# A change to a kernel

A Trainium2 kernel in raw Bass. Each change is traced through the code before it is run; then its result is given, and at the end why.

## The inputs

The reference program's inputs, by name, type and shape:

~~~text
L0_attn_hidden_states: float32 [8, 256, 256]
L0_attn_Wq: float32 [2048, 256]
L0_attn_Wk: float32 [2048, 256]
L0_attn_Wv: float32 [4096, 256]
L0_attn_Wo: float32 [256, 4096]
L0_attn_Wq_conv: float32 [2048, 128, 4]
L0_attn_bq_conv: float32 [2048]
L0_attn_Wk_conv: float32 [2048, 128, 4]
L0_attn_bk_conv: float32 [2048]
L0_attn_Wg: float32 [16, 256]
L0_attn_bg: float32 [16]
L0_attn_Wb: float32 [16, 256]
L0_attn_bb: float32 [16]
L0_ffn_gate_w: float32 [256, 7]
L0_ffn_expert_bias: float32 [7]
L0_ffn_shared_w1: float32 [1, 256, 256]
L0_ffn_shared_w2: float32 [1, 128, 256]
L0_ffn_routed_w1: float32 [7, 256, 256]
L0_ffn_routed_w2: float32 [7, 128, 256]
L1_attn_w_qkv: float32 [768, 256]
L1_attn_w_swiglu: float32 [2048, 256]
L1_attn_w_out: float32 [256, 1024]
L1_ffn_gate_w: float32 [8, 256]
L1_ffn_w1: float32 [8, 176, 256]
L1_ffn_w2: float32 [8, 176, 256]
L1_ffn_w3: float32 [8, 256, 176]
L1_ffn_sw1: float32 [352, 256]
L1_ffn_sw2: float32 [352, 256]
L1_ffn_sw3: float32 [256, 352]
L2_attn_wq: float32 [256, 256]
L2_attn_bq: float32 [256]
L2_attn_wk: float32 [256, 256]
L2_attn_bk: float32 [256]
L2_attn_wv: float32 [256, 256]
L2_attn_bv: float32 [256]
L2_attn_wo: float32 [256, 256]
L2_attn_bo: float32 [256]
L2_ffn_Wsh_up: float32 [2, 256, 128]
L2_ffn_Wsh_down: float32 [2, 128, 256]
L2_ffn_Wrt_up: float32 [16, 256, 128]
L2_ffn_Wrt_down: float32 [16, 128, 256]
L2_ffn_W_router: float32 [256, 16]
L3_attn_Wq: float32 [16, 256]
L3_attn_Wk: float32 [16, 256]
L3_attn_Wog: float32 [256, 256]
L3_attn_Wig: float32 [256, 256]
L3_attn_g_weight: float32 [256]
L3_ffn_W_router: float32 [8, 256]
L3_ffn_W_sgate: float32 [1, 256]
L3_ffn_Ws_gate_up: float32 [256, 1408]
L3_ffn_Ws_down: float32 [704, 256]
L3_ffn_We_gate_up: float32 [8, 256, 352]
L3_ffn_We_down: float32 [8, 176, 256]
~~~

## The kernel

This version passes the check below. Parts that the changes do not touch are left out, as marked.

~~~python
import concourse.bass as bass
from concourse import mybir
from contextlib import ExitStack
F32 = mybir.dt.float32
F32R = mybir.dt.float32r
BF16 = mybir.dt.bfloat16
I32 = mybir.dt.int32
F16 = mybir.dt.float16
ACT = mybir.ActivationFunctionType
ALU = mybir.AluOpType
AX = mybir.AxisListType
P = 128
B, S, D = 8, 256, 256
T = B * S
NT = T // P
KC = D // P
W = 512
NW = T // W
# ... lines 19 to 22 left out
L1_E, L1_I, L1_IS = 8, 176, 352
# ... lines 24 to 34 left out
PIECE = HEAD_COLS // PIECES
# ... lines 36 to 40 left out
NH, HD = 32, 8
# ... lines 42 to 45 left out
GK, GC = 16, 32
# ... lines 47 to 52 left out
        self.J, self.comb, self.E = J, comb, E
        self.act, self.gated, self.scale = act, gated, scale
        self.ncomb = comb[1] - comb[0]
        self.cols = (2 if gated else 1) * KC * P + D
class Sparse:
    def __init__(self, E, F, J, pre, act, gated, router):
        self.E, self.F, self.J, self.pre, self.act, self.gated, self.router = E, F, J, pre, act, gated, router
        self.ups = 2 if gated else 1
        self.cols = self.ups * KC * P + D
        self.HC = 2 if F > P else 1
        self.hid = F // self.HC
        self.piece = 608 if gated else 512
        self.per = 2 if gated else 1
        self.ecols = self.piece * self.per
        self.base = J * self.cols
        self.width = self.base + E * self.ecols
        self.pieces = J + E * self.per
        self.blocks = (2 * T + E * (P - 1)) // P
        self.steps = NW * J
        self.early = pre * J
# ... lines 73 to 78 stand in the diff
    def __init__(self, kind, name, before, tailed):
        self.kind, self.name = kind, name
        self.f = FFNS[name] if kind == 'ffn' else None
        self.m = MOES[name] if kind == 'moe' else None
        self.tailed, self.next = tailed, None
        (self.pieces, self.steps, self.prods, self.ln, self.tr, self.l0, self.moe, self.added, self.blocks, self.xd, self.gates) = before
# ... lines 85 to 88 left out
MOES = {
# ... lines 90 to 94 left out
RAW_SLOTS, RAW_COLS = 4, 768
MOEW = max(_m.width for _m in MOES.values())
MAXB = max(_m.blocks for _m in MOES.values())
# ... lines 98 to 103 stand in the diff
def build(nc, d, out):
    with ExitStack() as ctx:
# ... lines 106 to 110 left out
        class Region:
            def __init__(self, lo, hi):
                self.hi, self.at = hi, lo
            def put(self, name, shape, dt=F32):
                t = nc.alloc_sbuf_tensor_at(name, shape, dt, offset=self.at)
                self.at += size_of(shape, dt)
                assert self.at <= self.hi, (name, self.at - self.hi)
                return t
        main = Region(-(-nc.sbuf_base // 64) * 64, nc.sbuf_usable_end)
        X = main.put('X', [P, NT, D])
        XTH = main.put('XTH', [P, KC, T], F32R)
        xtl = main.at
        XTL = main.put('XTL', [P, KC, T], F32R)
        RAW = main.put('RAW', [P, RAW_SLOTS, RAW_COLS])
        IDZ = main.put('IDZ', [P, S])
        TAB = main.put('TAB', [P, 2, P])
# ... lines 127 to 135 stand in the diff
        ST6 = main.put('ST6', [P, NT, 6])
        MV = main.put('MV', [P, NT, 2])
        VE = main.put('VE', [P, 2 * NT])
        SD = main.put('SD', [P, 2 * NT])
        NB = main.put('NB', [P, NT])
# ... lines 141 to 147 stand in the diff
        SGT = main.put('SGT', [P, NT])
        POSI = main.put('POSI', [P, 2 * NT], I32)
        IDX = main.put('IDX', [P, NBP], I32)
        EBI = main.put('EBI', [1, NBP], I32)
        xn0 = main.at
        XN = main.put('XN', [P, NT, D])
        a0, a1 = main.at, nc.sbuf_usable_end
# ... lines 155 to 167 left out
        r = Region(xn0, a0)
        GS = r.put('GS', [P, 2, W])
# ... lines 170 to 176 stand in the diff
        SHL = r.put('SHL', [P, 2, W], F32R)
        xn3 = r.at
        XNR = r.put('XNR', [P, GROUP, D])
        MXG = Region(xn3, a0).put('MXG', [P, XGS, D])
        r = Region(a0, a1)
# ... lines 182 to 212 stand in the diff
        SG = r.put('SG', [112, T])
        SQ = r.put('SQ', [112, T])
# ... lines 215 to 223 left out
        PL = r.put('PL', [P, 2, TRI], F32R)
# ... lines 225 to 314 left out
        bank = [ctx.enter_context(nc.psum_tensor(f'bank{i}', [P, W], F32)) for i in range(8)]
# ... lines 316 to 322 left out
        consts = sem('consts')
        raw_in = [sem(f'raw_in{i}') for i in range(RAW_SLOTS)]
        w_hi = sem('w_hi')
# ... lines 326 to 330 left out
        logits, lg_sb, lg_turned = sem('logits'), sem('lg_sb'), sem('lg_turned')
        l0_in, l0_out, l0_score, l0_comb = (sem(n) for n in ('l0_in', 'l0_out', 'l0_score', 'l0_comb'))
        shared_done = sem('shared_done')
        r_logits, routed, r_exp, r_prefix, r_hot, r_hot_read = (sem(n) for n in (
# ... lines 335 to 339 left out
        b_turned, b_xhi, b_xlo, b_up, b_act, b_hid, b_hturned, b_hhi, b_hlo, b_down, b_kept = (sem(n) for n in (
# ... lines 341 to 375 left out
        for s in STAGES:
            kind, _, name = s.partition(':')
            tailed = len(stages) and stages[-1].kind == 'moe' and kind in ('moe', 'attn2')
# ... lines 379 to 418 left out
        step = Steps()
        def f32(ap):
            return ap.bitcast(F32)
        def mm3(o, lhs, rhs, start, stop):
            (lh, ll), (rh, rl) = lhs, rhs
            nc.tensor.matmul(o, lh, rh, start=start, stop=False)
            nc.tensor.matmul(o, lh, rl, start=False, stop=False)
            return nc.tensor.matmul(o, ll, rh, start=False, stop=stop)
        def xt(k, lo, n):
            return XTH[:, k, bass.ds(lo, n)], XTL[:, k, bass.ds(lo, n)]
        RING = (6, 7, 4, 5)
        TURN_BANKS = (6, 7, 2, 3)
        HALF = NT // 2
        def tiles_of(g):
            return range(GROUP * g, GROUP * (g + 1)), slice(GROUP * g, GROUP * (g + 1))
# ... lines 434 to 441 stand in the diff
            if st.tailed:
                dve.wait_ge(x_done, st.xd - NT + GROUP * (g + 1))
# ... lines 444 to 449 left out
            nc.vector.tensor_scalar(VE[:, part], MV[:, part, 1], LN_EPS, None, ALU.add).then_inc(ln_var, 1)
        def front_root(act, st, g):
            act.wait_ge(ln_var, GROUPS * st.ln + g + 1)
            nc.scalar.activation(SD[:, tiles_of(g)[1]], VE[:, tiles_of(g)[1]], ACT.Sqrt).then_inc(ln_sd, 1)
        def front_deviations(dve, st, g):
            part = tiles_of(g)[1]
            dve.wait_ge(ln_sd, GROUPS * st.ln + g + 1)
            step(nc.vector.reciprocal(RS[:, part], SD[:, part]))
            nc.vector.scalar_tensor_tensor(NB[:, part], MV[:, part, 0], -1.0, RS[:, part], ALU.mult, ALU.mult).then_inc(ln_rs, 1)
        def front_norm(act, st, g):
# ... lines 460 to 464 left out
            for t in tiles_of(g)[0]:
                nc.scalar.activation(rows_of(st, t), X[:, t, :], ACT.Identity, bias=NB[:, t:t + 1],
                                     scale=RS[:, t:t + 1]).then_inc(xn_ready, 1)
# ... lines 468 to 471 left out
        def front_turn(pe, st, p):
            banks = banks_of(st)
            pe.wait_ge(xn_ready, st.ln * NT + 2 * p + 2)
            if p >= len(banks):
                pe.wait_ge(xt_lo, st.tr * HALF + p - len(banks) + 1)
            turn_pair(bank[banks[p % len(banks)]], XNR if st.tailed else XN, p, GROUP if st.tailed else NT)
        def front_high(act, st, p):
            banks = banks_of(st)
            pair_high(act, bank[banks[p % len(banks)]], st.tr, p)
        def front_low(dve, st, p):
            banks = banks_of(st)
            pair_low(dve, bank[banks[p % len(banks)]], st.tr, p)
        def front_vector(dve, st):
            for g in range(GROUPS + 2):
# ... lines 486 to 488 left out
                    front_deviations(dve, st, g - 1)
                if g >= 2 and st.kind != 'attn1':
# ... lines 491 to 515 stand in the diff
                    last = nc.tensor.transpose(o[:, (2 * k + q) * P:(2 * k + q + 1) * P],
                                               src[:, (2 * p + q) % slots, k * P:(k + 1) * P], ID)
            last.then_inc(turned, 1)
        def pair_high(act, o, n, p):
            act.wait_ge(turned, n * HALF + p + 1)
            nc.scalar.activation(XTH[:, :, p * 2 * P:(p + 1) * 2 * P], o[:, :].rearrange('p (k t) -> p k t', k=KC),
                                 ACT.Copy).then_inc(xt_hi, 1)
        def pair_low(dve, o, n, p):
            dve.wait_ge(xt_hi, n * HALF + p + 1)
            part = slice(p * 2 * P, (p + 1) * 2 * P)
            nc.vector.tensor_tensor(XTL[:, :, part], o[:, :].rearrange('p (k t) -> p k t', k=KC), f32(XTH[:, :, part]),
                                    ALU.subtract).then_inc(xt_lo, 1)
        def turn_tensor(pe, n, src, ready, before):
            for p in range(HALF):
                pe.wait_ge(ready, before + 2 * p + 2)
                if p >= len(RING):
                    pe.wait_ge(xt_lo, n * HALF + p - len(RING) + 1)
# ... lines 533 to 536 left out
        def turn_vector(dve, n):
            for p in range(HALF):
                pair_low(dve, bank[RING[p % len(RING)]], n, p)
# ... lines 540 to 546 stand in the diff
            act.wait_ge(logits, 4 * st.l0 + s + 1)
            if st.l0 or s:
                act.wait_ge(lg_turned, 4 * st.l0 + s)
            nc.scalar.activation(LGF[0:st.f.E, :], o[0:st.f.E, :], ACT.Copy).then_inc(lg_sb, 1)
        def logits_turned(pe, st, o, s):
            E = st.f.E
            pe.wait_ge(lg_sb, 4 * st.l0 + s + 1)
# ... lines 554 to 645 left out
        def up_tensor(pe, st, j, a, tok, before=None):
# ... lines 647 to 668 left out
            def down(j):
                pe.wait_ge(h_ready, before + (j + 1))
                down_tensor(st, j, j % 2, j == j0, False)
# ... lines 672 to 740 left out
        def ffn_tensor(pe, st):
            if st.name == 'L0':
                front_tensor(pe, st)
                route0_tensor(pe, st)
                def up(n):
                    up_tensor(pe, st, 0, n % 2, n * W).then_inc(up_done, 1)
                def down(n):
                    pe.wait_ge(h_ready, st.steps + n + 1)
                    if n:
                        pe.wait_ge(shared_done, NW * st.l0 + n)
                    down_tensor(st, 0, n % 2, True, True)
# ... lines 752 to 779 left out
        def ffn_vector(dve, st):
            if st.name == 'L0':
                front_vector(dve, st)
                route0_vector(dve, st)
                def hidden(n):
                    dve.wait_ge(act_done, st.steps + n + 1)
                    nc.vector.tensor_tensor(HF[:, n % 2, :], GS[:, n % 2, :], bank[2 + n % 2][:, :], ALU.mult).then_inc(h_done, 1)
                    if n >= 2:
                        dve.wait_ge(down_done, st.steps + n - 1)
                    dve.wait_ge(hh_done, st.steps + n + 1)
                    nc.vector.tensor_tensor(HL[:, n % 2, :], HF[:, n % 2, :], f32(HH[:, n % 2, :]), ALU.subtract).then_inc(h_ready, 1)
# ... lines 791 to 800 left out
                dve.wait_ge(shared_done, NW * (st.l0 + 1))
# ... lines 802 to 804 left out
        LOGIT, COUNT = 4, 5
        INDEX_COL = 256
        X_BANK, UP_BANK, TURNED_BANK, DOWN_BANK = (2, 4), (0, 1), (3, 6), (5, 7)
        def slots_of(st, e_major, E):
# ... lines 809 to 819 stand in the diff
            if w == 0:
                pe.wait_ge(w_ready, st.pieces + j + 1)
            for u in range(m.ups):
                for k in range(KC):
                    col = j * m.cols + (u * KC + k) * P
                    last = mm3(bank[2 * u + s % 2][:, :], (MWH[:, col:col + P], MWL[:, col:col + P]), xt(k, w * W, W),
                               k == 0, k == KC - 1)
            last.then_inc(up_done, 1)
        def shared_down(pe, st, s):
# ... lines 829 to 834 left out
            for u in range(W // P):
                hid = slice(u * P, (u + 1) * P)
# ... lines 837 to 840 left out
        def moe_prefix(pe, st):
            n = st.m.E * NT
            counted = MB[:, 0:st.m.E, :].rearrange('p e t -> p (e t)')
            pe.wait_ge(routed, 4 * st.moe + 2)
            nc.tensor.matmul(bank[COUNT][:, 0:n], TRB[:, 0, :], counted, start=True, stop=True)
            nc.tensor.matmul(bank[COUNT][:, 256:256 + n], TRB[:, 1, :], counted, start=True, stop=True).then_inc(r_prefix, 1)
        def moe_inverse(pe, st, c):
            chunks = 2 * NT // CHUNK
            pe.wait_ge(r_hot, chunks * st.moe + c + 1)
            for i in range(CHUNK):
                last = nc.tensor.matmul(bank[LOGIT][:, INDEX_COL:INDEX_COL + NBP], BHOT[:, c % 2, i, :], AHOT[:, c % 2, i, :],
                                        start=c == 0 and i == 0, stop=c == chunks - 1 and i == CHUNK - 1)
            last.then_inc(r_hot_read, 1)
        def moe_tensor(pe, st):
            m = st.m
            F2 = m.ups * m.F
# ... lines 857 to 875 stand in the diff
                if b >= 2:
                    pe.wait_ge(b_xlo, n - 1)
# ... lines 878 to 881 left out
            def up(b, col):
                n = st.blocks + b
                pe.wait_ge(b_xlo, n + 1)
                if b >= 2:
                    pe.wait_ge(b_hid, n - 1)
# ... lines 887 to 893 stand in the diff
                n = st.blocks + b
                pe.wait_ge(b_hid, n + 1)
                if b >= 2:
# ... lines 897 to 903 stand in the diff
                pe.wait_ge(b_hlo, n + 1)
                if b >= 2:
# ... lines 906 to 942 stand in the diff
            some = EBI[0:1, b:min(b + CHUNK, m.blocks)]
            _, values = nc.values_load_multi_w_load_instructions(
# ... lines 945 to 947 left out
        def shared_scalar(act, st, s):
# ... lines 949 to 955 left out
            nc.scalar.activation(SHH[:, a, :], SGS[:, a, :], ACT.Copy).then_inc(hh_done, 1)
        def piece_of(m, j):
            return (j * m.cols, m.cols) if j < m.J else (m.base + (j - m.J) * m.piece, m.piece)
        def pieces_by(m, s):
            return m.pieces if s == m.early else max(min(m.J, 4), -(-m.pieces * s // m.early))
        def pieces_high(act, st, lo, hi):
            for j in range(lo, hi):
                n = st.pieces + j
                at_, cols = piece_of(st.m, j)
                act.wait_ge(raw_in[n % RAW_SLOTS], 16 * (n // RAW_SLOTS + 1))
                nc.scalar.activation(MWH[:, at_:at_ + cols], RAW[:, n % RAW_SLOTS, 0:cols], ACT.Copy).then_inc(w_hi, 1)
        def moe_scalar(act, st):
# ... lines 968 to 1018 stand in the diff
                            front_store(act, nx, g)
# ... lines 1020 to 1033 left out
        def moe_shift(dve, st):
            E = st.m.E
            lg = bank[LOGIT][:, 0:256].rearrange('p (t e) -> p t e', e=16)[:, :, 0:E]
            dve.wait_ge(r_logits, HALF * (st.moe + 1))
            step(nc.vector.tensor_reduce(MS[:, 0, :], lg, AX.X, ALU.max))
            nc.vector.tensor_tensor(ML1[:, :, 0:E], lg, MS[:, 0, :].unsqueeze(2).to_broadcast([P, NT, E]), ALU.subtract).then_inc(routed, 1)
        def moe_first(dve, st):
            E = st.m.E
            me = ME[:, :, 0:E]
# ... lines 1043 to 1049 stand in the diff
            step(nc.vector.scalar_tensor_tensor(MT[:, :, 0:E], MM[:, 0, :, 0:E], -4.0, ME[:, :, 0:E], ALU.mult, ALU.add))
            moe_best(st, 1)
            nc.vector.tensor_tensor(MB[:, 0:E, :].rearrange('p e t -> p t e'), MM[:, 0, :, 0:E], MM[:, 1, :, 0:E], ALU.add).then_inc(routed, 1)
        def moe_places(dve, st):
# ... lines 1054 to 1060 stand in the diff
            step(nc.vector.tensor_tensor(some, SCN[:, 0:E, NT - 1:NT].to_broadcast([P, E, NT]),
                                         M128[:, :].unsqueeze(1).to_broadcast([P, E, NT]), ALU.is_gt))
            step(nc.vector.tensor_reduce(NBL[:, 0:E], some, AX.X, ALU.add))
            step(nc.vector.tensor_tensor_scan(CBE[:, 0:E], ONE16[:, 0:E], NBL[:, 0:E], 0.0, ALU.mult, ALU.add))
            step(nc.vector.tensor_tensor(EBE[:, 0:E], CBE[:, 0:E], NBL[:, 0:E], ALU.subtract))
            step(nc.vector.tensor_tensor(SCN[:, 0:E, :], SCN[:, 0:E, :], totals, ALU.subtract))
# ... lines 1067 to 1099 stand in the diff
        def shared_vector(dve, st, s):
            a = s % 2
# ... lines 1102 to 1105 left out
            nc.vector.tensor_tensor(SHL[:, a, :], SGS[:, a, :], f32(SHH[:, a, :]), ALU.subtract).then_inc(h_ready, 1)
# ... lines 1107 to 1119 left out
        def combine(dve, st, t):
# ... lines 1121 to 1124 left out
            for c in range(2):
                i = 2 * n + c
                dve.wait_ge(y_in[n % (YGS // 2)], 32 * (n // (YGS // 2) + 1))
# ... lines 1128 to 1132 left out
        def moe_vector(dve, st):
            m = st.m
            if not st.tailed:
# ... lines 1136 to 1216 stand in the diff
            pool.wait_ge(xn_out, 16 * GROUPS * (st.moe + 1))
            pool.wait_ge(routed, 4 * st.moe + 4)
# ... lines 1219 to 1227 left out
            for t in range(NT):
                if t >= YGS // 2:
                    pool.wait_ge(x_done, st.xd + t - YGS // 2 + 1)
# ... lines 1231 to 1665 left out
                def values(h):
                    if h >= 0 and h % HPC == 0:
                        pe.wait_ge(v_put, at(nc.tensor, b, 2, h // HPC + 1))
                        if prev:
                            pe.wait_ge(o_norm, at(nc.tensor, b, 2, h // HPC - 1))
                    pe.wait_ge(s_copied, n0 + (h + 1))
                    c, g, j, a = h % NH // HPC, h % NH // HPG, h % HPG, h % RING2
                    o = bank[(2, 6)[c]][32 * (g % 4):32 * (g % 4) + 32, 0:S]
                    for t, (all_q, cols) in enumerate(((slice(0, S), slice(0, S)), (slice(P, S), slice(S, TRI)))):
                        last = nc.tensor.matmul(o[:, all_q], VX[:, t, g, j, :], PT[:, a, cols], start=t == 0 and j == 0,
                                                stop=t == 1 and j == HPG - 1)
                    last.then_inc(s_pv, 1)
# ... lines 1678 to 1732 left out
            def values(b):
                act.wait_ge(proj_done, at(nc.scalar, b, 3, 2))
                for c in range(KC):
                    nc.scalar.activation(VT[:, c, :], bank[1][:, c * S:(c + 1) * S], ACT.Identity, bias=ABIAS[:, 2, c:c + 1]).then_inc(v_plus, 1)
# ... lines 1737 to 2085 left out
        def _(pool):
            for st in stages:
# ... lines 2088 to 2101 left out
                if st.kind == 'ffn':
                    if st.name == 'L0':
                        pool.dma_start(SEL[:, 0:st.f.ncomb * P], d['selL0']).then_inc(sel_in, 16)
                    cols = st.f.cols
# ... lines 2106 to 2140 left out
                if st.kind == 'attn3':
                    attn3_scalar(act, st)
# ... lines 2143 to 2157 stand in the diff
                    dve.wait_ge(x_done, st.xd)
                if st.kind == 'ffn':
# ... lines 2160 to 2172 left out
def kernel(**a):
# ... lines 2174 to 2182 left out
        return np.ascontiguousarray(np.concatenate(parts, axis=2))
# ... lines 2184 to 2195 left out
    def experts(gate, up, down):
        E, F = down.shape[0], down.shape[1]
        HC = 2 if F > P else 1
# ... lines 2199 to 2203 left out
        return np.concatenate([k(gate), k(up), rows], axis=3).reshape(2 * E, P, 2 * F + D)
# ... lines 2205 to 2225 left out
    q['parts'] = -np.stack([(row == 1) | (row == 2), row == 2], axis=1).astype(np.float32)
    q['ebias'] = padded(a['L0_ffn_expert_bias'], 8).reshape(1, 8)
# ... lines 2228 to 2234 stand in the diff
    cand = np.arange(112)[:, None] % 16
    bits = (cand << np.array(SHIFTS)).astype(np.int32)
# ... lines 2237 to 2255 left out
    late = p[:, None] < p
# ... lines 2257 to 2276 left out
~~~

## The check

Each version is built for the chip and then run in the instruction-level simulator with its race detector on. The run must end, and the outputs must be finite and agree with the reference within bounds. A version can fail by a data race, a semaphore race, a deadlock, NaN or inf, wrong values, a read of memory that it has not written, or a refusal by the build. The simulator fills memory that was never written with NaN and refuses most reads of bytes that still belong to an earlier tile.

## Change 1, to the kernel above

~~~diff
--- before.py
+++ after.py
@@ -73,6 +73,8 @@
         self.late = self.steps - self.early
     def added_in(self, w):
         return max(0, (w + 1) * self.J - self.early)
+    def front_of(self, g):
+        return max(self.slot_of(GROUP * g + GROUP - 1), self.late + g)
     def slot_of(self, t):
         return max(1 + t // 2, self.added_in(t // (W // P)))
 class Stage:
@@ -98,6 +100,7 @@
 NBP = 48
 CHUNK = 8
 XGS, YGS = 4, 8
+LAGS, DEEP = 2, 3
 GROUP = W // P
 GROUPS = NT // GROUP
 STAGES = ['ffn:L0','attn0','ffn:L0','moe:L1','attn1','ffn:AFT','moe:L1','moe:L2','attn2','moe:L2','moe:L3','attn3','moe:L3']
@@ -127,9 +130,10 @@
         ID, BLK, ONE = TAB[:, 0, :], TAB[0:112, 1, 0:112], TAB[0:112, 1, 112:113]
         ONE16 = main.put('ONE16', [P, 16])
         CSH = main.put('CSH', [112, len(SHIFTS)], I32)
-        RWR = main.put('RWR', [P, 4, KC, 16])
-        RWH = main.put('RWH', [P, 4, KC, 16], F32R)
-        RWL = main.put('RWL', [P, 4, KC, 16], F32R)
+        RWS = main.put('RWS', [P, 4, KC, 64], F32R)
+        HALVES = main.put('HALVES', [32, 16])
+        SEVEN = main.put('SEVEN', [P, 2 * NT], I32)
+        SIZES = main.put('SIZES', [P, 8])
         EB = main.put('EB', [P, 8])
         ORD = main.put('ORD', [P, 16])
         PARTS = main.put('PARTS', [112, 2])
@@ -141,7 +145,7 @@
         RS = main.put('RS', [P, 2 * NT])
         TRB = main.put('TRB', [P, 2, P], BF16)
         IOH = main.put('IOH', [P, P], F16)
-        IDF = main.put('IDF', [P, NT])
+        IDH = main.put('IDH', [P, NT], F16)
         M128 = main.put('M128', [P, NT])
         RST = main.put('RST', [P, 16, NT])
         W12 = main.put('W12', [P, 2, NT])
@@ -170,7 +174,8 @@
         HT = r.put('HT', [P, 2, W])
         HF = r.put('HF', [P, 2, W])
         r = Region(xn0, a0)
-        MCR = r.put('MCR', [P, 3 * P + 2 * NT + 16 * NT])
+        RWR = r.put('RWR', [P, 4, KC, 16])
+        MCR = r.put('MCR', [P, 3 * P + 2 * NT + 16 * NT + 16])
         r = Region(xn0, a0)
         SGS = r.put('SGS', [P, 2, W])
         SHH = r.put('SHH', [P, 2, W], F32R)
@@ -182,31 +187,36 @@
         MWH = r.put('MWH', [P, MOEW], F32R)
         MWL = r.put('MWL', [P, MOEW], F32R)
         m0 = r.at
+        PRD = Region(r.at, a1).put('PRD', [P, 2, NT, 16])
         ML1 = r.put('ML1', [P, NT, 16])
         ME = r.put('ME', [P, NT, 16])
         MM = r.put('MM', [P, 2, NT, 16])
         MT = r.put('MT', [P, NT, 16])
         MB = r.put('MB', [P, 16, NT], BF16)
         SCN = r.put('SCN', [P, 16, NT])
-        PRD = r.put('PRD', [P, 2, NT, 16])
+        r2 = Region(m0, a1)
+        AHOT = r2.put('AHOT', [P, 2, CHUNK, NBP], F16)
+        BHOT = r2.put('BHOT', [P, 2, CHUNK, P], F16)
+        HOT = r2.put('HOT', [P, CHUNK, NBP], F16)
+        EBC = r2.put('EBC', [1, NBP, 16])
+        r = Region(max(r.at, r2.at), a1)
         MS = r.put('MS', [P, 2, NT])
         NBL, CBE, EBE = (r.put(n, [P, 16]) for n in ('NBL', 'CBE', 'EBE'))
         POS = r.put('POS', [P, 2 * NT])
-        PLI, PBI = (r.put(n, [P, 2 * NT], I32) for n in ('PLI', 'PBI'))
-        LOF, BLF = (r.put(n, [P, 2 * NT]) for n in ('LOF', 'BLF'))
+        PBI = r.put('PBI', [P, 2 * NT], I32)
+        LOH, BLH = (r.put(n, [P, 2 * NT], F16) for n in ('LOH', 'BLH'))
         EBF = r.put('EBF', [1, NBP])
-        r2 = Region(m0, a1)
-        AHOT = r2.put('AHOT', [P, 2, CHUNK, NBP], F16)
-        BHOT = r2.put('BHOT', [P, 2, CHUNK, P], F16)
-        EBC = r2.put('EBC', [1, NBP, 16])
         r = Region(m0, a1)
-        GH = r.put('GH', [P, 2, D], F32R)
-        GL = r.put('GL', [P, 2, D], F32R)
-        HB = r.put('HB', [P, 2, L1_I])
-        HTH = r.put('HTH', [P, 2, 2, P], F32R)
-        HTL = r.put('HTL', [P, 2, 2, P], F32R)
         YS = r.put('YS', [P, 3, D])
-        YG = Region(m0, a1).put('YG', [P, YGS, D])
+        HB = r.put('HB', [P, DEEP, L1_I])
+        HTH = r.put('HTH', [P, DEEP, 2, P], F32R)
+        HTL = r.put('HTL', [P, DEEP, 2, P], F32R)
+        r = Region(xn0, xn3)
+        GH = r.put('GH', [P, DEEP, D], F32R)
+        GL = r.put('GL', [P, DEEP, D], F32R)
+        r = Region(m0, a1)
+        YG = r.put('YG', [P, YGS, D])
+        LGS = r.put('LGS', [32, 2, 2 * P])
         l0w = FFNS['L0'].J * FFNS['L0'].cols * 4
         r = Region(a0 + l0w, a0 + MAXW * 4)
         SC = r.put('SC', [112, T])
@@ -434,8 +444,6 @@
         def rows_of(st, t):
             return XNR[:, t % GROUP, :] if st.tailed else XN[:, t, :]
         def banks_of(st):
-            if st.tailed:
-                return (5,)
             return TURN_BANKS if st.kind == 'moe' else RING
         def front_moments(dve, st, g):
             tiles, part = tiles_of(g)
@@ -491,25 +499,29 @@
                     front_low(dve, st, 2 * g - 4)
                     front_low(dve, st, 2 * g - 3)
         def front_scalar(act, st):
-            for g in range(GROUPS + 2):
+            for g in range(GROUPS + 3):
                 if g < GROUPS:
                     front_root(act, st, g)
                 if 1 <= g < GROUPS + 1:
                     front_norm(act, st, g - 1)
                     if st.kind == 'moe':
                         front_store(act, st, g - 1)
-                if g >= 2 and st.kind != 'attn1':
-                    front_high(act, st, 2 * g - 4)
-                    front_high(act, st, 2 * g - 3)
+                for p in (2 * g - 4, 2 * g - 3):
+                    if 0 <= p < HALF and st.kind != 'attn1':
+                        front_high(act, st, p)
+                    if 0 <= p - 1 < HALF and st.kind == 'moe':
+                        logits_high(act, st, p - 1)
         def front_tensor(pe, st):
-            for p in range(HALF):
-                front_turn(pe, st, p)
+            for p in range(HALF + 2):
+                if p < HALF:
+                    front_turn(pe, st, p)
                 if p == 0:
                     pe.wait_ge(consts, 4)
-                if p and st.kind == 'moe':
-                    moe_logits(pe, st, p - 1)
-            if st.kind == 'moe':
-                moe_logits(pe, st, HALF - 1)
+                if st.kind == 'moe':
+                    if 1 <= p < HALF + 1:
+                        moe_logits(pe, st, p - 1)
+                    if p >= 2:
+                        logits_sum(pe, st, p - 2)
         def turn_pair(o, src, p, slots):
             for k in range(KC):
                 for q in range(2):
@@ -540,7 +552,7 @@
         def logits_tensor(st, o, s):
             ff = st.f
             for k in range(KC):
-                last = mm3(o[0:ff.E, :], (RWH[:, 0, k, 0:ff.E], RWL[:, 0, k, 0:ff.E]), xt(k, s * W, W),
+                last = mm3(o[0:ff.E, :], (RWS[:, 0, k, 0:ff.E], RWS[:, 0, k, 16:16 + ff.E]), xt(k, s * W, W),
                            k == 0, k == KC - 1)
             last.then_inc(logits, 1)
         def logits_kept(act, st, o, s):
@@ -809,11 +821,24 @@
             return bank[COUNT][:, e_major * 256:e_major * 256 + E * NT].rearrange('p (e t) -> p e t', t=NT)
         def moe_logits(pe, st, p):
             pe.wait_ge(xt_lo, st.tr * HALF + p + 1)
-            for t in (2 * p, 2 * p + 1):
-                for k in range(KC):
-                    last = mm3(bank[LOGIT][:, t * 16:(t + 1) * 16], xt(k, t * P, P),
-                               (RWH[:, st.m.router, k, :], RWL[:, st.m.router, k, :]), k == 0, k == KC - 1)
+            o = bank[p % 2][0:32, 0:2 * P]
+            for k in range(KC):
+                x = slice(p * 2 * P, (p + 1) * 2 * P)
+                nc.tensor.matmul(o, RWS[:, st.m.router, k, 0:32], XTH[:, k, x], start=k == 0, stop=False)
+                last = nc.tensor.matmul(o, RWS[:, st.m.router, k, 32:64], XTL[:, k, x], start=False, stop=k == KC - 1)
+            last.then_inc(logits, 1)
+        def logits_sum(pe, st, p):
+            pe.wait_ge(lg_sb, 2 * NW + HALF * st.moe + p + 1)
+            for q in range(2):
+                t = 2 * p + q
+                last = nc.tensor.matmul(bank[LOGIT][:, t * 16:(t + 1) * 16], LGS[:, p % 2, q * P:(q + 1) * P], HALVES[:, :],
+                                        start=True, stop=True)
             last.then_inc(r_logits, 1)
+        def logits_high(act, st, p):
+            act.wait_ge(logits, 2 * NW + HALF * st.moe + p + 1)
+            if p >= 2:
+                act.wait_ge(r_logits, HALF * st.moe + p - 1)
+            nc.scalar.activation(LGS[:, p % 2, :], bank[p % 2][0:32, 0:2 * P], ACT.Copy).then_inc(lg_sb, 1)
         def shared_up(pe, st, s):
             m = st.m
             w, j = divmod(s, m.J)
@@ -857,19 +882,18 @@
             if not st.tailed:
                 front_tensor(pe, st)
             for s in range(m.early):
+                shared_up(pe, st, s)
+                if s == 2:
+                    moe_prefix(pe, st)
+                if s == 4:
+                    moe_inverse(pe, st, 0)
                 if s == 5:
-                    moe_inverse(pe, st, 3)
-                shared_up(pe, st, s)
-                if s == 1:
-                    moe_prefix(pe, st)
-                if s == 3:
-                    moe_inverse(pe, st, 0)
-                if s == 4:
                     moe_inverse(pe, st, 1)
-                    moe_inverse(pe, st, 2)
                 if s:
                     shared_down(pe, st, s - 1)
+            moe_inverse(pe, st, 2)
             shared_down(pe, st, m.early - 1)
+            moe_inverse(pe, st, 3)
             def turn(b):
                 n = st.blocks + b
                 pe.wait_ge(x_in[n % XGS], 16 * (n // XGS + 1))
@@ -887,7 +911,7 @@
                 for k in range(KC):
                     part = bass.ds(col + k * (m.piece if m.gated else P), F2)
                     x = slice(k * P, (k + 1) * P)
-                    last = mm3(bank[UP_BANK[b % 2]][:, 0:F2], (GH[:, b % 2, x], GL[:, b % 2, x]), (MWH[:, part], MWL[:, part]),
+                    last = mm3(bank[UP_BANK[b % 2]][:, 0:F2], (GH[:, b % DEEP, x], GL[:, b % DEEP, x]), (MWH[:, part], MWL[:, part]),
                                k == 0, k == KC - 1)
                 last.then_inc(b_up, 1)
             def turn_hidden(b):
@@ -897,7 +921,7 @@
                     pe.wait_ge(b_hlo, n - 1)
                 for c in range(m.HC):
                     last = nc.tensor.transpose(bank[TURNED_BANK[b % 2]][0:m.hid, c * P:(c + 1) * P],
-                                               HB[:, b % 2, c * m.hid:(c + 1) * m.hid], ID)
+                                               HB[:, b % DEEP, c * m.hid:(c + 1) * m.hid], ID)
                 last.then_inc(b_hturned, 1)
             def down(b, col):
                 n = st.blocks + b
@@ -906,37 +930,39 @@
                     pe.wait_ge(b_kept, n - 1)
                 for c in range(m.HC):
                     part = bass.ds(col + c * m.piece + (F2 if m.gated else KC * P), D)
-                    last = mm3(bank[DOWN_BANK[b % 2]][:, 0:D], (HTH[0:m.hid, b % 2, c, :], HTL[0:m.hid, b % 2, c, :]),
+                    last = mm3(bank[DOWN_BANK[b % 2]][:, 0:D], (HTH[0:m.hid, b % DEEP, c, :], HTL[0:m.hid, b % DEEP, c, :]),
                                (MWH[0:m.hid, part], MWL[0:m.hid, part]), c == 0, c == m.HC - 1)
                 last.then_inc(b_down, 1)
             pe.wait_ge(routed, 4 * st.moe + 3)
             pe.wait_ge(w_ready, st.pieces + m.pieces)
             cols = []
-            for b in range(m.blocks + 3):
+            for b in range(m.blocks + 3 * LAGS):
                 if b < m.blocks:
                     if b % CHUNK == 0:
                         cols += expert_columns(m, b)
                     turn(b)
-                if 1 <= b < m.blocks + 1:
-                    up(b - 1, cols[b - 1])
-                if 2 <= b < m.blocks + 2:
-                    turn_hidden(b - 2)
-                if b >= 3:
-                    down(b - 3, cols[b - 3])
+                if LAGS <= b < m.blocks + LAGS:
+                    up(b - LAGS, cols[b - LAGS])
+                if 2 * LAGS <= b < m.blocks + 2 * LAGS:
+                    turn_hidden(b - 2 * LAGS)
+                if 3 * LAGS <= b:
+                    down(b - 3 * LAGS, cols[b - 3 * LAGS])
             nx = st.next
-            for k in range(m.slot_of(NT - 1) + (4 if nx else 1)):
+            for k in range(m.front_of(GROUPS - 1) + (5 if nx else 1)):
                 for g in range(GROUPS if nx else 0):
-                    done = m.slot_of(GROUP * g + GROUP - 1)
-                    if k == done + 3 and nx.kind == 'moe':
-                        moe_logits(pe, nx, 2 * g)
-                        moe_logits(pe, nx, 2 * g + 1)
+                    done = m.front_of(g)
                     if k == done + 2:
                         front_turn(pe, nx, 2 * g)
+                        front_turn(pe, nx, 2 * g + 1)
+                    if nx.kind == 'moe':
+                        if k == done + 3:
+                            moe_logits(pe, nx, 2 * g)
+                            moe_logits(pe, nx, 2 * g + 1)
+                        if k == done + 4:
+                            logits_sum(pe, nx, 2 * g)
+                            logits_sum(pe, nx, 2 * g + 1)
                 if k < m.late:
                     shared_up(pe, st, m.early + k)
-                for g in range(GROUPS if nx else 0):
-                    if k == m.slot_of(GROUP * g + GROUP - 1) + 2:
-                        front_turn(pe, nx, 2 * g + 1)
                 if 1 <= k <= m.late:
                     shared_down(pe, st, m.early + k - 1)
         def expert_columns(m, b):
@@ -968,51 +994,56 @@
             m = st.m
             if not st.tailed:
                 front_scalar(act, st)
-            pieces_high(act, st, 0, m.J if m.J < 4 else 4)
+            if st.tailed:
+                pieces_high(act, st, 0, min(m.J, 4))
             act.wait_ge(routed, 4 * st.moe + 1)
             if m.E + 1 == 9 and st.name == 'L3':
-                nc.scalar.activation(SGT[:, :].unsqueeze(2), bank[LOGIT][:, 0:256].rearrange('p (t e) -> p t e', e=16)[:, :, 8:9], ACT.Sigmoid)
+                nc.scalar.activation(SGT[:, :].unsqueeze(2), bank[LOGIT][:, 0:256].rearrange('p (t e) -> p t e', e=16)[:, :, 8:9], ACT.Sigmoid).then_inc(l0_score, 1)
+                act.wait_ge(l0_score, st.moe - 1)
+                nc.scalar.activation(SGT[:, :], SGT[:, :], ACT.Copy, scale=0.5)
             nc.scalar.activation(ME[:, :, 0:m.E], ML1[:, :, 0:m.E], ACT.Exp).then_inc(r_exp, 1)
             act.wait_ge(xn_out, 16 * GROUPS * (st.moe + 1))
             for s in range(m.early):
                 shared_scalar(act, st, s)
-                pieces_high(act, st, max(4 if m.J > 4 else m.J, pieces_by(m, s)), pieces_by(m, s + 1))
+                if st.tailed:
+                    pieces_high(act, st, pieces_by(m, s), pieces_by(m, s + 1))
             def high(b):
                 act.wait_ge(b_turned, st.blocks + b + 1)
-                nc.scalar.activation(GH[:, b % 2, :], bank[X_BANK[b % 2]][:, 0:D], ACT.Copy).then_inc(b_xhi, 1)
+                nc.scalar.activation(GH[:, b % DEEP, :], bank[X_BANK[b % 2]][:, 0:D], ACT.Copy).then_inc(b_xhi, 1)
             def hidden(b):
                 n = st.blocks + b
                 act.wait_ge(b_up, n + 1)
-                if b >= 2:
-                    act.wait_ge(b_hturned, n - 1)
-                act_of = nc.scalar.activation(HB[:, b % 2, 0:m.F], bank[UP_BANK[b % 2]][:, 0:m.F], m.act)
+                if b >= DEEP:
+                    act.wait_ge(b_hturned, n - DEEP + 1)
+                act_of = nc.scalar.activation(HB[:, b % DEEP, 0:m.F], bank[UP_BANK[b % 2]][:, 0:m.F], m.act)
                 act_of.then_inc(b_act if m.gated else b_hid, 1)
             def hidden_high(b):
                 n = st.blocks + b
                 act.wait_ge(b_hturned, n + 1)
-                nc.scalar.activation(HTH[0:m.hid, b % 2, 0:m.HC, :],
+                nc.scalar.activation(HTH[0:m.hid, b % DEEP, 0:m.HC, :],
                                      bank[TURNED_BANK[b % 2]][0:m.hid, 0:m.HC * P].rearrange('p (c t) -> p c t', t=P),
                                      ACT.Copy).then_inc(b_hhi, 1)
-            for b in range(m.blocks + 3):
+            for b in range(m.blocks + 2 * LAGS):
                 if b < m.blocks:
                     high(b)
-                if 1 <= b < m.blocks + 1:
-                    hidden(b - 1)
-                if 2 <= b < m.blocks + 2:
-                    hidden_high(b - 2)
+                if LAGS <= b < m.blocks + LAGS:
+                    hidden(b - LAGS)
+                if 2 * LAGS <= b:
+                    hidden_high(b - 2 * LAGS)
             if not m.gated:
                 nc.scalar.sem_inc(b_act, m.blocks)
             nx = st.next
-            for k in range(m.slot_of(NT - 1) + (3 if nx else 1)):
-                for g in range(GROUPS if nx else 0):
-                    if k == m.slot_of(GROUP * g + GROUP - 1) + 2:
-                        front_high(act, nx, 2 * g)
+            for k in range(m.front_of(GROUPS - 1) + (4 if nx else 1)):
                 if k < m.late:
                     shared_scalar(act, st, m.early + k)
                 for g in range(GROUPS if nx else 0):
-                    done = m.slot_of(GROUP * g + GROUP - 1)
+                    done = m.front_of(g)
                     if k == done + 2:
+                        front_high(act, nx, 2 * g)
                         front_high(act, nx, 2 * g + 1)
+                    if k == done + 3 and nx.kind == 'moe':
+                        logits_high(act, nx, 2 * g)
+                        logits_high(act, nx, 2 * g + 1)
                     if k == done + 1:
                         front_norm(act, nx, g)
                         if nx.kind == 'moe':
@@ -1043,7 +1074,7 @@
             dve.wait_ge(r_exp, st.moe + 1)
             step(nc.vector.tensor_reduce(MS[:, 1, :], me, AX.X, ALU.add))
             step(nc.vector.reciprocal(MS[:, 1, :], MS[:, 1, :]))
-            step(nc.vector.tensor_tensor(me, me, MS[:, 1, :].unsqueeze(2).to_broadcast([P, NT, E]), ALU.mult))
+            step(nc.vector.scalar_tensor_tensor(me, me, 0.5, MS[:, 1, :].unsqueeze(2).to_broadcast([P, NT, E]), ALU.mult, ALU.mult))
             moe_best(st, 0)
         def moe_second(dve, st):
             E = st.m.E
@@ -1054,7 +1085,6 @@
             E = st.m.E
             flat = lambda t: t[:, 0:E, :].rearrange('p e t -> p (e t)')
             before, totals = slots_of(st, 0, E), slots_of(st, 1, E)
-            step(nc.vector.tensor_scalar(W12[:, :, :], W12[:, :, :], 0.5, None, ALU.mult))
             dve.wait_ge(r_prefix, st.moe + 1)
             step(nc.vector.tensor_tensor_scan(flat(SCN), flat(RST), bank[COUNT][:, 256:256 + E * NT], 0.0, ALU.mult, ALU.add))
             some = PRD[:, 0, 0:E, :]
@@ -1067,33 +1097,36 @@
             step(nc.vector.tensor_tensor(SCN[:, 0:E, :], SCN[:, 0:E, :], before, ALU.add))
             step(nc.vector.scalar_tensor_tensor(SCN[:, 0:E, :], EBE[:, 0:E].unsqueeze(2).to_broadcast([P, E, NT]), float(P),
                                                 SCN[:, 0:E, :], ALU.mult, ALU.add))
+        def moe_slots(dve, st):
+            E = st.m.E
             step(nc.vector.tensor_tensor(PRD[:, :, :, 0:E], MM[:, :, :, 0:E],
                                          SCN[:, 0:E, :].rearrange('p e t -> p t e').unsqueeze(1).to_broadcast([P, 2, NT, E]), ALU.mult))
             step(nc.vector.tensor_reduce(POS[:, :].rearrange('p (c t) -> p c t', c=2), PRD[:, :, :, 0:E], AX.X, ALU.add))
-        def moe_slots(dve, st):
             step(nc.vector.tensor_copy(POSI[:, :], POS[:, :]))
-            step(nc.vector.tensor_scalar(PLI[:, :], POSI[:, :], P - 1, None, ALU.bitwise_and))
-            step(nc.vector.tensor_scalar(PBI[:, :], POSI[:, :], 7, None, ALU.logical_shift_right))
-            step(nc.vector.tensor_copy(LOF[:, :], PLI[:, :]))
-            step(nc.vector.tensor_copy(BLF[:, :], PBI[:, :]))
+            step(nc.vector.tensor_tensor(PBI[:, :], POSI[:, :], SEVEN[:, :], ALU.logical_shift_right))
+            nc.vector.tensor_tensor(BLH[:, :], PBI[:, :], ONE16[:, 0:1].to_broadcast([P, 2 * NT]), ALU.mult)
+            step(nc.vector.scalar_tensor_tensor(LOH[:, :], PBI[:, :], -float(P), POS[:, :], ALU.mult, ALU.add))
         def moe_hot(dve, st, c):
             chunks = 2 * NT // CHUNK
+            cols = slice(c * CHUNK, (c + 1) * CHUNK)
+            tiles = slice(c * CHUNK % NT, c * CHUNK % NT + CHUNK)
             if c >= 2:
                 dve.wait_ge(r_hot_read, chunks * st.moe + c - 1)
-            for i in range(CHUNK):
-                n = c * CHUNK + i
-                nc.vector.tensor_scalar(AHOT[:, c % 2, i, :], IOH[:, 0:NBP], BLF[:, n:n + 1], IDF[:, n % NT:n % NT + 1],
-                                        ALU.is_equal, ALU.mult)
-                last = nc.vector.tensor_scalar(BHOT[:, c % 2, i, :], IOH[:, :], LOF[:, n:n + 1], None, ALU.is_equal)
-            last.then_inc(r_hot, 1)
+            step(nc.vector.tensor_tensor(HOT[:, :, :], BLH[:, cols].unsqueeze(2).to_broadcast([P, CHUNK, NBP]),
+                                         IOH[:, 0:NBP].unsqueeze(1).to_broadcast([P, CHUNK, NBP]), ALU.is_equal))
+            step(nc.vector.tensor_tensor(AHOT[:, c % 2, :, :], HOT[:, :, :],
+                                         IDH[:, tiles].unsqueeze(2).to_broadcast([P, CHUNK, NBP]), ALU.mult))
+            nc.vector.tensor_tensor(BHOT[:, c % 2, :, :], LOH[:, cols].unsqueeze(2).to_broadcast([P, CHUNK, P]),
+                                    IOH[:, :].unsqueeze(1).to_broadcast([P, CHUNK, P]), ALU.is_equal).then_inc(r_hot, 1)
         def moe_experts(dve, st):
             m = st.m
             ebc = EBC[:, :, 0:m.E]
             step(nc.vector.tensor_tensor(ebc, IOH[0:1, 0:NBP].unsqueeze(2).to_broadcast([1, NBP, m.E]),
                                          CBE[0:1, 0:m.E].unsqueeze(1).to_broadcast([1, NBP, m.E]), ALU.is_ge))
             step(nc.vector.tensor_reduce(EBF[:, :], ebc, AX.X, ALU.add))
-            step(nc.vector.tensor_scalar(EBF[:, :], EBF[:, :], float(m.E - 1), float(m.ecols), ALU.min, ALU.mult))
-            nc.vector.tensor_scalar(EBI[:, :], EBF[:, :], float(m.base), None, ALU.add).then_inc(routed, 1)
+            ecols, base = (SIZES[0:1, 2 * m.router + i:2 * m.router + i + 1].to_broadcast([1, NBP]) for i in range(2))
+            step(nc.vector.scalar_tensor_tensor(EBF[:, :], EBF[:, :], float(m.E - 1), ecols, ALU.min, ALU.mult))
+            nc.vector.tensor_tensor(EBI[:, :], EBF[:, :], base, ALU.add).then_inc(routed, 1)
         def moe_index(dve, st):
             dve.wait_ge(r_hot_read, 2 * NT // CHUNK * (st.moe + 1))
             nc.vector.tensor_copy(IDX[:, :], bank[LOGIT][:, INDEX_COL:INDEX_COL + NBP]).then_inc(routed, 1)
@@ -1136,81 +1169,82 @@
                 front_vector(dve, st)
             moe_shift(dve, st)
             moe_first(dve, st)
-            moe_second(dve, st)
             for s in range(m.early):
                 shared_vector(dve, st, s)
                 if s % m.J == 0 and s:
                     shared_add(dve, st, s // m.J - 1)
                 if s == 0:
+                    moe_second(dve, st)
+                if s == 1:
                     moe_places(dve, st)
-                if s == 1:
+                if s == 2:
                     moe_slots(dve, st)
                     moe_hot(dve, st, 0)
+                if s == 3:
                     moe_hot(dve, st, 1)
-                if s == 2:
                     moe_experts(dve, st)
-                    if st.name == 'L3':
-                        step(nc.vector.tensor_scalar(SGT[:, :], SGT[:, :], 0.5, None, ALU.mult))
+                if s == 4:
                     moe_hot(dve, st, 2)
-                if s == 3:
+                if s == 5:
                     moe_hot(dve, st, 3)
                     moe_index(dve, st)
             shared_add(dve, st, m.pre - 1)
             def low(b):
                 n = st.blocks + b
                 dve.wait_ge(b_xhi, n + 1)
-                nc.vector.tensor_tensor(GL[:, b % 2, :], bank[X_BANK[b % 2]][:, 0:D], f32(GH[:, b % 2, :]),
+                nc.vector.tensor_tensor(GL[:, b % DEEP, :], bank[X_BANK[b % 2]][:, 0:D], f32(GH[:, b % DEEP, :]),
                                         ALU.subtract).then_inc(b_xlo, 1)
             def product(b):
                 dve.wait_ge(b_act, st.blocks + b + 1)
-                nc.vector.tensor_tensor(HB[:, b % 2, 0:m.F], HB[:, b % 2, 0:m.F], bank[UP_BANK[b % 2]][:, m.F:2 * m.F], ALU.mult).then_inc(b_hid, 1)
+                nc.vector.tensor_tensor(HB[:, b % DEEP, 0:m.F], HB[:, b % DEEP, 0:m.F], bank[UP_BANK[b % 2]][:, m.F:2 * m.F], ALU.mult).then_inc(b_hid, 1)
             def hidden_low(b):
                 dve.wait_ge(b_hhi, st.blocks + b + 1)
-                nc.vector.tensor_tensor(HTL[0:m.hid, b % 2, 0:m.HC, :],
+                nc.vector.tensor_tensor(HTL[0:m.hid, b % DEEP, 0:m.HC, :],
                                         bank[TURNED_BANK[b % 2]][0:m.hid, 0:m.HC * P].rearrange('p (c t) -> p c t', t=P),
-                                        f32(HTH[0:m.hid, b % 2, 0:m.HC, :]), ALU.subtract).then_inc(b_hlo, 1)
+                                        f32(HTH[0:m.hid, b % DEEP, 0:m.HC, :]), ALU.subtract).then_inc(b_hlo, 1)
             def keep(b):
                 n = st.blocks + b
                 dve.wait_ge(b_down, n + 1)
                 if n >= 3:
                     dve.wait_ge(y_out[n % 3], 16 * (n // 3))
                 nc.vector.tensor_copy(YS[:, n % 3, :], bank[DOWN_BANK[b % 2]][:, 0:D]).then_inc(b_kept, 1)
-            for b in range(m.blocks + 3):
+            for b in range(m.blocks + 3 * LAGS):
                 if b < m.blocks:
                     low(b)
-                if m.gated and 1 <= b < m.blocks + 1:
-                    product(b - 1)
-                if 2 <= b < m.blocks + 2:
-                    hidden_low(b - 2)
-                if b >= 3:
-                    keep(b - 3)
+                if m.gated and LAGS <= b < m.blocks + LAGS:
+                    product(b - LAGS)
+                if 2 * LAGS <= b < m.blocks + 2 * LAGS:
+                    hidden_low(b - 2 * LAGS)
+                if 3 * LAGS <= b:
+                    keep(b - 3 * LAGS)
             nx = st.next
-            for k in range(m.slot_of(NT - 1) + (3 if nx else 1)):
-                for g in range(GROUPS if nx else 0):
-                    if k == m.slot_of(GROUP * g + GROUP - 1) + 2:
-                        front_low(dve, nx, 2 * g)
+            for k in range(m.front_of(GROUPS - 1) + (3 if nx else 1)):
                 if k < m.late:
                     shared_vector(dve, st, m.early + k)
                 for w in range(m.pre, NW):
                     if k == m.added_in(w):
                         shared_add(dve, st, w)
                 for g in range(GROUPS if nx else 0):
-                    done = m.slot_of(GROUP * g + GROUP - 1)
+                    done = m.front_of(g)
                     if k == done + 1:
                         front_deviations(dve, nx, g)
                     if k == done + 2:
+                        front_low(dve, nx, 2 * g)
                         front_low(dve, nx, 2 * g + 1)
                 for t in range(NT):
                     if k == m.slot_of(t):
                         combine(dve, st, t)
                 for g in range(GROUPS if nx else 0):
-                    if k == m.slot_of(GROUP * g + GROUP - 1):
+                    if k == m.front_of(g):
                         front_moments(dve, nx, g)
         def moe_pool(pool, st):
             m = st.m
             for j in range(m.pieces):
                 n = st.pieces + j
                 at_, cols = piece_of(m, j)
+                if not st.tailed:
+                    pool.wait_ge(raw_in[n % RAW_SLOTS], 16 * (n // RAW_SLOTS + 1))
+                    nc.gpsimd.tensor_copy(MWH[:, at_:at_ + cols], RAW[:, n % RAW_SLOTS, 0:cols]).then_inc(w_hi, 1)
                 pool.wait_ge(w_hi, n + 1)
                 nc.gpsimd.tensor_tensor(MWL[:, at_:at_ + cols], RAW[:, n % RAW_SLOTS, 0:cols], f32(MWH[:, at_:at_ + cols]),
                                         ALU.subtract).then_inc(w_ready, 1)
@@ -2143,15 +2177,22 @@
         @block.vector
         def _(dve):
             dve.wait_ge(ld_c, 128)
-            nc.vector.tensor_copy(RWH[:, :, :, :], RWR[:, :, :, :]).then_inc(consts, 1)
             nc.vector.tensor_copy(TRB[:, :, :], MCR[:, 0:2 * P].rearrange('p (n m) -> p n m', n=2)).then_inc(consts, 1)
             nc.vector.tensor_copy(IOH[:, :], MCR[:, 2 * P:3 * P]).then_inc(consts, 1)
-            nc.vector.tensor_copy(IDF[:, :], MCR[:, 3 * P:3 * P + NT])
+            nc.vector.tensor_copy(IDH[:, :], MCR[:, 3 * P:3 * P + NT])
             nc.vector.tensor_copy(M128[:, :], MCR[:, 3 * P + NT:3 * P + 2 * NT])
-            nc.vector.tensor_copy(RST[:, :, :].rearrange('p e t -> p (e t)'), MCR[:, 3 * P + 2 * NT:])
+            nc.vector.tensor_copy(RST[:, :, :].rearrange('p e t -> p (e t)'), MCR[:, 3 * P + 2 * NT:3 * P + 2 * NT + 16 * NT])
             nc.vector.memset(ONE16[:, :], 1.0)
-            dve.wait_ge(consts, 1)
-            nc.vector.tensor_tensor(RWL[:, :, :, :], RWR[:, :, :, :], f32(RWH[:, :, :, :]), ALU.subtract).then_inc(consts, 1)
+            nc.vector.tensor_copy(HALVES[:, :], MCR[0:32, 3 * P + 2 * NT + 16 * NT:])
+            nc.vector.memset(SEVEN[:, :], 7)
+            for m in MOES.values():
+                nc.vector.memset(SIZES[:, 2 * m.router:2 * m.router + 1], float(m.ecols))
+                nc.vector.memset(SIZES[:, 2 * m.router + 1:2 * m.router + 2], float(m.base))
+            nc.vector.memset(RWS[:, :, :, 48:64].bitcast(F32), 0.0)
+            nc.vector.tensor_copy(RWS[:, :, :, 0:16], RWR[:, :, :, :]).then_inc(consts, 1)
+            dve.wait_ge(consts, 3)
+            nc.vector.tensor_copy(RWS[:, :, :, 32:48], RWR[:, :, :, :])
+            nc.vector.tensor_tensor(RWS[:, :, :, 16:32], RWR[:, :, :, :], f32(RWS[:, :, :, 0:16]), ALU.subtract).then_inc(consts, 1)
             dve.wait_ge(ld_x, 16)
             for st in stages:
                 if st.xd:
@@ -2228,7 +2269,8 @@
     p = np.arange(P)
     tile = np.arange(NT)
     q['moec'] = np.concatenate([p[:, None] < p, np.ones((P, P)), np.broadcast_to(p, (P, P)), p[:, None] + P * tile,
-                                np.broadcast_to(P * tile, (P, NT)), np.broadcast_to(np.tile(tile > 0, 16), (P, 16 * NT))],
+                                np.broadcast_to(P * tile, (P, NT)), np.broadcast_to(np.tile(tile > 0, 16), (P, 16 * NT)),
+                                p[:, None] % 16 == np.arange(16)],
                                axis=1).astype(np.float32)
     q['tables'] = np.stack([np.eye(P), p[:, None] // 16 == p // 16], axis=1).astype(np.float32)
     q['tables'][:, 1, 112:] = 1.0
~~~

### Trace

1. Hunks in order.
 - `front_of`, `LAGS, DEEP = 2, 3`: tail slots and pipeline depth.
 - RWR moves to xn0. RWS, HALVES, SEVEN, SIZES and IDH are new.
 - PRD lies over ML1/ME. HOT is new. GH/GL move to xn0, and LGS follows YG.
 - Tailed turns use the full bank rings.
 - Router logits: banks 0/1, then LGS, then bank 4.
 - PE, ACT and DVE block loops are re-lagged. moe_prefix, moe_inverse, moe_second, moe_places, moe_slots, moe_hot, moe_experts and moe_index move.
 - Half scaling moves into ME and SGT. Pool makes MWH in untailed stages.
 - Constants and the `moec` table are extended.

2. Layout from m0, in bytes. ML1 0-1024, ME -2048, MM -4096, MT -5120, MB -5632, SCN -6656. PRD 0-2048. AHOT 0-1536, BHOT -5632, HOT -6400, EBC -9472, then MS and the rest to about 10368. Does PRD destroy live ME? The last ME read is the stepped MT operation in `moe_second` (s 0); PRD is first written in `moe_places` (s 1). HOT over SCN: SCN's last read is the stepped PRD product, before hot(0). MB under BHOT is read by the prefix matmuls, and `dve.wait_ge(r_prefix, ...)` precedes. All three close.

3. Block phase: YS 0-3072, HB -5184, HTH -8256, HTL -11328. The old set ended at 12672. Main grows by 768 bytes (RWS 2048+64+128+64 against 1536, sizes rounded up to 64; IDH saves nothing), so this region ends earlier than before. Totals of the attention regions cannot be formed. HB(0) waits for b_up, which follows inverse(3) on PE, so BHOT is finished.

4. GH/GL occupy xn0 to +6144, over SGS and part of SHH. Can high(0) overwrite SGS too early? It waits for b_turned; PE turn(0) follows shared_down(early-1), whose h_ready means DVE finished reading SGS. The Trainium skill says matmuls complete in program order, so SHH has been read too. On the way back, ACT passes b_hturned of the last block after the last up. Closed both ways.

5. Depth 3. At PE trip b: turn(b), up(b-2), turn_hidden(b-4), down(b-6). high(3) writes GH slot 0 after turn(3); up(0) ran in trip 2. hidden(3) waits `n - DEEP + 1`, block 0's turn. hidden_high(3) waits for turn_hidden(3) in trip 7; down(0) ran in trip 6. PSUM keeps b%2: up(b) waits b_hid of b-2, turn_hidden waits b_hlo of b-2, down waits b_kept of b-2. Last trips: PE/DVE reach blocks+5 with down/keep(blocks-1), ACT reaches blocks+3 with hidden_high(blocks-1). No wait points forward. The lag of 6 is below CHUNK 8; the register lines are left out.

6. Routing schedule, is there a cycle? DVE at s=1 waits r_prefix; PE gives it after shared_up(2), needing routed +2 from DVE s=0. DVE s=4 hot(2) waits inverse(0), which PE runs after shared_up(4) with r_hot 1 from s=2. DVE s=5 hot(3) needs inverse(1), run after shared_up(5). moe_index then needs inverse(3), after shared_down(early-1). With early = 6, shared_down(5) needs shared_vector(5), already issued. With early above 6 this would be a cycle. The MOES lines are left out. The old PE placement at s==5 requires at least 6, and 352 shared columns suggest J=3, pre=2. Six fits.

7. Logits. Rows 0-15 collect high*xh + high*xl, rows 16-31 low*xh, since columns 32:48 repeat high and 48:64 are zero. HALVES (p%16 == column) adds both rows: the same three products as mm3. It is written before the third consts increment, and PE waits 4. `2 * NW` = 8 matches two L0 stages of four increments; HALF per moe stage follows. Untailed trip p: logits(p-1) reuses the bank of p-3, whose sum in trip p-1 waited for lg_sb. In the tail, g ascends, so sum(g) precedes logits(g+1) in one k. logits_high(p) waits r_logits for p-2, protecting LGS. A 32-row output and K=32 are legal.

8. Tail banks 6,7,2,3 against late shared work: front_of ≥ late+g, so turns start at k ≥ late+2, while shared_down ends at late. shared_add(3) is at k=late on DVE, ahead of front_deviations at late+1, hence ahead of xn_ready. Closed. Trip counts +5, +4, +3 cover done+4, +3, +2. Next-stage MS over LGS waits for every r_logits.

9. Values: IDH reaches 2047, exact in fp16. LOH = POS - 128*PBI is at most 127, BLH at most 47. BLH has no step, but LOH follows it on the strict-FIFO VectorE, and the stepped completion of LOH comes before hot reads. SIZES columns 2..7 belong to routers 1..3. ME scaled by 0.5 keeps the ordering, and -4 still excludes the first choice; W12 comes out halved as before.

10. SGT: wait value st.moe-1 is 3 for index 4 and 4 for index 5, consistent with one l0_score per L0 stage plus this one. That L0 line is left out. The later Exp increments r_exp, which DVE waits for.

11. Pool copy: `pool.wait_ge(raw_in...)`, then MWH written at a0. Formerly ACT wrote it after front_scalar, hence after the previous stage. Is any wait left protecting earlier weights or attention buffers there? None is printed in moe_pool; the stage-head Pool lines 2088-2101 are left out. Pool issues the SEL DMA at a stage head too, which suggests a stage wait there. w_hi changing hands is ordered: Pool waits each earlier count, and ACT reaches the next stage's pieces only after PE has waited for all w_ready.

12. Constants: RWR and MCR at xn0 lie under XN, and XN is written after ln_rs, later on DVE than their reads. `dve.wait_ge(consts, 3)` covers the high copy. The MCR slice widths sum to 688, matching the table.

13. Printed lines show no certain fault. The riskiest access is Pool's early MWH write, whose guard is not printed; next come early = 6 and l0_score. The riskiest printed reuse, GH over SGS, is closed by the h_ready wait before turn(0). The forecast is a pass, with a data race as the main alternative.

Verdict before the run: it passes the check (chance of passing: 66 in 100).

### Result

The version passed the check. It also gave the right result on a Trainium2 chip.

## Why change 1 passed

A near version failed with a data race:

~~~text
RaceCondition: Single-core race (core 0)
WRITE(LGS_104) without proper synchronization with prior op WRITE(YG_131) that updates y_in0 to 464, but this WRITE only waited on y_in0 >= 448. The prior op is SDMA packets on SWDGE queue 0 (qPoolDynamic) engines 0,1,2,3,4,5,6,7,8,9,10,11,12,13,14,15 (#286 on engine 0).
Prior Instruction I-2949 :  PL DMACopy out=[dt.float32@YG_131_set:[[2048, 128], [1, 256]]] in=[dt.float32@dyo_set:[[256, 6016], [1, 256]], dt.int32@POSI_77_set+8:[[32, 128], [1, 1]], R[Pool_last_index_2947]] queue=qPoolDynamic mode=Copy oob_is_err=True cce_op=AluOpType.bypass single_packet=False ant_dge_precooked=False  update:S[y_in0]+=16
[cut]
~~~

From that version to this one:

~~~diff
--- before.py
+++ after.py
@@ -188,5 +188,4 @@
         MWL = r.put('MWL', [P, MOEW], F32R)
         m0 = r.at
-        LGS = r.put('LGS', [32, 2, 2 * P])
         PRD = Region(r.at, a1).put('PRD', [P, 2, NT, 16])
         ML1 = r.put('ML1', [P, NT, 16])
@@ -216,5 +215,7 @@
         GH = r.put('GH', [P, DEEP, D], F32R)
         GL = r.put('GL', [P, DEEP, D], F32R)
-        YG = Region(m0, a1).put('YG', [P, YGS, D])
+        r = Region(m0, a1)
+        YG = r.put('YG', [P, YGS, D])
+        LGS = r.put('LGS', [32, 2, 2 * P])
         l0w = FFNS['L0'].J * FFNS['L0'].cols * 4
         r = Region(a0 + l0w, a0 + MAXW * 4)
~~~

The new `LGS` buffer is written inside the tail of a mixture stage. There `logits_high(act, nx, 2 * g)` works for the next stage while Pool still gathers rows into `YG` for later tiles. `logits_high` waits only for `logits` and `r_logits`; it does not wait for gathers still in flight. The code's rule is placement: `r = Region(m0, a1)`, then `YG`, then `LGS` from the same region. `YG` takes 8*256*4 = 8192 bytes and `LGS` offsets 8192 to 10239, so they are disjoint.

The near version put `LGS` at `m0`, offsets 0 to 2047, over `YG` slots 0 and 1. Its message names `WRITE(LGS_104)` against `WRITE(YG_131)`, with `y_in0` waited to 448 while the gather raises it to 464. One semaphore gains 4*32 = 128 per stage, so 448 is 3*128 + 64. The third use in the fourth mixture stage is tile 8, slot 0, matching `POSI_77_set+8`.

Other users of the new bytes are ordered. `HTH`/`HTL` are last read by `down` matmuls, earlier on PE than the matmuls that raise `logits`. The next `MS` write waits for all `r_logits`.

The trace in hindsight. The forecast was right, but the decisive pair was never tested: step 1 noted "LGS follows YG", and no later step set `LGS` against gathers in flight. Step 7 covers only `LGS` slot reuse, and step 8 only the later `MS` write. Step 13 ranks GH over SGS as the riskiest printed reuse and so passes over the near version's fault.

The recounted sizes (768, 12672, 11328, 10368, 688) and semaphore values hold.

Steps 6 (early = 6), 10 (the other `l0_score`) and 11 (Pool's stage-head waits) rested on left-out lines or a guess, as did step 9's halved `W12`. The passing run leaves no deadlock, race or wrong value from them in this configuration; it does not show the unseen lines.

To carry over. When a scratch buffer is added to a region that several phases share, list every buffer over its bytes that is live at its write, including DMA gathers running ahead for later tiles, and find disjoint offsets or a wait for each.
